# A change to a kernel

A Trainium2 kernel in raw Bass. Each change is traced through the code before it is run; then its result is given, and at the end why.

## The inputs

From the reference program:

~~~python
kernel_name = 'mk_pixart_resid_d4_seqx_r8_5deb8b'
~~~

The reference program's inputs, by name, type and shape:

~~~text
x: float32 [4, 512, 128]
ctx_1024: float32 [4, 77, 128]
condB_tau: float32 [4]
fside_BxS2_0: float32 [4, 77]
condB_pt: float32 [4]
_lenS2: int32 [4]
L0_xcond_Wq: float32 [128, 128]
L0_xcond_bq: float32 [128]
L0_xcond_Wk: float32 [128, 128]
L0_xcond_bk: float32 [128]
L0_xcond_Wv: float32 [128, 128]
L0_xcond_bv: float32 [128]
L0_xcond_Wo: float32 [128, 128]
L0_xcond_bo: float32 [128]
L0_ffn_router_w: float32 [128, 16]
L0_ffn_router_b: float32 [16]
L0_ffn_w1: float32 [16, 128, 256]
L0_ffn_b1: float32 [16, 256]
L0_ffn_w2: float32 [16, 256, 128]
L0_ffn_b2: float32 [16, 128]
L1_xcond_Wq: float32 [128, 128]
L1_xcond_bq: float32 [128]
L1_xcond_Wk: float32 [128, 128]
L1_xcond_bk: float32 [128]
L1_xcond_Wv: float32 [128, 128]
L1_xcond_bv: float32 [128]
L1_xcond_Wo: float32 [128, 128]
L1_xcond_bo: float32 [128]
L1_ffn_Wr: float32 [128, 8]
L1_ffn_br: float32 [8]
L1_ffn_W1: float32 [8, 128, 256]
L1_ffn_b1: float32 [8, 256]
L1_ffn_W2: float32 [8, 256, 128]
L1_ffn_b2: float32 [8, 128]
L2_xcond_W_a: float32 [128, 128]
L2_xcond_W_c: float32 [128, 256]
L2_ffn_in_proj_w: float32 [384, 128]
L2_ffn_in_proj_b: float32 [384]
L2_ffn_out_w: float32 [128, 128]
L2_ffn_out_b: float32 [128]
L2_ffn_ln1_g: float32 [128]
L2_ffn_ln1_b: float32 [128]
L2_ffn_router_w: float32 [8, 128]
L2_ffn_router_b: float32 [8]
L2_ffn_w1: float32 [8, 128, 128]
L2_ffn_b1: float32 [8, 128]
L2_ffn_w2: float32 [8, 128, 128]
L2_ffn_b2: float32 [8, 128]
L2_ffn_ln2_g: float32 [128]
L2_ffn_ln2_b: float32 [128]
L3_xcond_Wq: float32 [128, 128]
L3_xcond_bq: float32 [128]
L3_xcond_Wk: float32 [128, 128]
L3_xcond_bk: float32 [128]
L3_xcond_Wv: float32 [128, 128]
L3_xcond_bv: float32 [128]
L3_xcond_Wo: float32 [128, 128]
L3_xcond_bo: float32 [128]
L3_ffn_gate_w: float32 [16, 128]
L3_ffn_gate_bias: float32 [16]
L3_ffn_w1: float32 [16, 64, 128]
L3_ffn_w2: float32 [16, 128, 64]
L3_ffn_w3: float32 [16, 64, 128]
L3_ffn_ws1: float32 [64, 128]
L3_ffn_ws2: float32 [128, 64]
L3_ffn_ws3: float32 [64, 128]
~~~

## The kernel

This version passes the check below. Parts that the changes do not touch are left out, as marked.

~~~python
from contextlib import ExitStack
import numpy as np
import concourse.bass as bass
from concourse import mybir
from concourse.alu_op_type import AluOpType as ALU
F32 = mybir.dt.float32
BF16 = mybir.dt.bfloat16
U32 = mybir.dt.uint32
I32 = mybir.dt.int32
ACT = mybir.ActivationFunctionType
AX = mybir.AxisListType
P = 128
NB = 4
SQ = 512
TPB = SQ // P
NT = NB * TPB
SK = 77
CK = NB * SK
NH = 16
DK = P // NH
NG = 4
HPG = NH // NG
PAIRS = NH // 2
EPS = 1e-5
ATT_SCALE = float(np.float32(1.0) / np.sqrt(np.float32(DK)))
BIG = 1e30
WINDOW, DEV_POW, MASKED = 16.0, 128.0, 1e9
ATTN, MOE, LOCAL, MHA, GLU = "attn", "moe", "local", "mha", "glu"
LAYERS = [ATTN, MOE, ATTN, MOE, LOCAL, MHA, ATTN, GLU]
NL = len(LAYERS)
ATTN_NO = {0: 0, 2: 1, 6: 2}
EXPERTS = {1: 16, 3: 8, 5: 8, 7: 16}
HIDDEN_CHUNKS = {1: 2, 3: 2, 5: 1}
GLU_PAIRS = 9
ROWS = {}
ROWS_N = 0
# ... lines 37 to 41 left out
CONSTS = {}
CONSTS_N = 0
# ... lines 44 to 47 left out
COLS = {}
COLS_N = 0
# ... lines 50 to 53 left out
WIDE = ("wide0", "wide1")
SMALL = ("small0", "small1")
ACC = ("acc0", "acc1")
BANK = {"wide0": 0, "wide1": 2, "small0": 4, "small1": 5, "acc0": 6, "acc1": 7}
def num_row(h):
    return 32 * (h % 4) + 8 * ((h // 4) % 2) + 16 * (h // 8)
class Slots:
    def __init__(self, made, read):
        self.made, self.read = made, read
        self.uses = dict.fromkeys(BANK, 0)
        self.turn = {}
        self.where = {}
    def take(self, job, kind):
        turn = self.turn.get(kind, 0)
        self.turn[kind] = turn + 1
        slot = kind[turn % len(kind)]
        self.uses[slot] += 1
        self.where[job] = (slot, self.uses[slot])
        return slot
    def before(self, job):
        slot, n = self.where[job]
        return (self.read[slot], n - 1) if n > 1 else None
    def is_made(self, job):
        slot, n = self.where[job]
        return self.made[slot], n
    def is_read(self, job):
        slot, n = self.where[job]
        return self.read[slot], n
    def bank(self, job):
        return BANK[self.where[job][0]]
def build(nc, A, out):
    with ExitStack() as ctx:
        def sb(name, shape, dt=F32):
            return ctx.enter_context(nc.sbuf_tensor("s_" + name, shape, dt))
        def sem(name):
            return ctx.enter_context(nc.semaphore(name))
        PS = ctx.enter_context(nc.psum_tensor("psum_all", [P, 8, 512], F32))
        X = sb("x_resid", [P, NT, P])
        XN = sb("x_normed", [P, NT, P])
        XT = sb("x_turned", [P, NB, SQ])
        consts = sb("consts", [P, CONSTS_N])
        rows = sb("rows", [P, ROWS_N])
        cols = sb("cols", [P, COLS_N])
        ctxT = sb("ctxT", [P, CK])
        ctxN = sb("ctxN", [SK, NB, P])
        wattn = sb("wattn", [P, 3, 4, P])
        arena = sb("arena", [P, 8192])
        w1 = {1: arena[:, 0:4096].rearrange("p (e h) -> p e h", e=16)}
        w2 = {1: arena[:, 4096:8192].rearrange("p (e c d) -> p e c d", e=16, c=2)}
        w1[3] = sb("w1_3", [P, 8, 256])
        w2[3] = sb("w2_3", [P, 8, 2, P])
        w1[5] = sb("w1_5", [P, 8, P])
        w2[5] = sb("w2_5", [P, 8, 1, P])
        w1[7], w3_7, w2[7] = (arena[:, 1152 * j:1152 * j + 1152].rearrange("p (e c) -> p e c", e=GLU_PAIRS)
                              for j in range(3))
        b2 = {1: sb("b2_1", [16, P]), 3: sb("b2_3", [8, P]), 5: sb("b2_5", [8, P])}
        router = sb("router", [P, 16 + 8 + 8 + 16])
        rw = {1: router[:, 0:16], 3: router[:, 16:24], 5: router[:, 24:32], 7: router[:, 32:48]}
        wloc = sb("wloc", [P, 3, P])
        win5 = sb("win5", [P, 4 * P])
        QKV = arena[:, 0:6144].rearrange("p (t s c) -> p t s c", t=NB, s=TPB)
        H5 = sb("h5", [P, NT, P])
        PV5 = w1[3][:, :, :].rearrange("p e c -> p (e c)")
        LCTX = w2[3][:, :, :, :].rearrange("p e c d -> p (e c d)").rearrange("p (t j d) -> p t j d", t=NB, j=TPB)
        stats = sb("stats", [P, TPB, 6])
        mv = sb("mv", [P, 2, TPB, 2])
        vare = sb("vare", [P, 2, TPB])
        rstd = sb("rstd", [P, 2, TPB])
        mhalf = sb("minus_half", [P, TPB])
        KS1 = sb("ks1", [P, NH, CK], BF16)
        KS2 = sb("ks2", [P, NH, CK], BF16)
        att = sb("att", [P, 6, SQ])
        spare = att[:, :, :].rearrange("p a b -> p (a b)")
        kf, kr = spare[:, 0:CK], spare[:, CK:2 * CK]
        kparts = spare[:, 2 * CK:2 * CK + 3 * CK // 2].bitcast(BF16).rearrange("p (j s) -> p j s", j=3)
        KB = spare[:, 1078:1078 + 3 * HPG * CK // 2].bitcast(BF16).rearrange("p (j h s) -> p j h s", j=3, h=HPG)
        keep = spare[:, 0:CK].rearrange("p (b s) -> p b s", b=NB)
        negm = spare[:, CK:2 * CK].rearrange("p (b s) -> p b s", b=NB)
        Eloc = spare[:, 2 * CK:3 * CK]
        Gc = spare[0:SK, 3 * CK:3 * CK + NB * P].rearrange("p (b d) -> p b d", b=NB)
        m5 = spare[:, 1536:2560].rearrange("p (a b c) -> p a b c", a=2, b=2)
        V2 = sb("v2", [SK, NB, NH, 32])
        tscale = sb("tscale", [P, NB])
        QS = 3
        qf = sb("qf", [P, SQ])
        qr = sb("qr", [P, SQ])
        qparts = sb("qparts", [P, 3, SQ], BF16)
        T1 = sb("t1", [P, QS, NG, SQ], BF16)
        T2 = sb("t2", [P, QS, NG, SQ], BF16)
        nmx = sb("nmx", [P, 2, TPB, NH])
        nmxh = sb("nmxh", [P, TPB, NH], BF16)
        nmx2 = sb("nmx2", [P, 2, TPB, 2 * NH])
        ES = 3
        HS = 3
        hT = sb("hT", [P, HS, 2, SQ])
        Eexp = hT[0:SK, :, :, :]
        gl = hT
        PROD = (arena[:, 6144:8192], hT[:, 0:2, :, :].rearrange("p a b c -> p (a b c)"))
        drow = hT[0:1, 0, :, :].rearrange("p a b -> p (a b)")[:, 0:3 * CK].rearrange("p (j s) -> p j s", j=3)
        dparts = hT[0:1, 1, 0, 0:3 * CK // 2].bitcast(BF16).rearrange("p (j s) -> p j s", j=3)
        LPT = T1[:, 0:2, :, :].rearrange("p a b c -> p (a b c)").bitcast(F32).rearrange("p (b c) -> p b c", b=NB)
        LS = (T2[:, 0:2, :, :].rearrange("p a b c -> p (a b c)").bitcast(F32)[:, 0:NB * TPB * SK]
              .rearrange("p (b i s) -> p b i s", b=NB, i=TPB))
        C = sb("combine", [P, NT, 16])
        cT = sb("cT", [64, 2, SQ])
        cT7 = cT[:, 0, :].bitcast(BF16).rearrange("p (a b) -> p a b", a=2)
        lg = sb("lg", [P, TPB, 16])
        v8 = sb("v8", [P, TPB, 8])
        i8 = sb("i8", [P, TPB, 8], U32)
        if8 = sb("if8", [P, TPB, 8])
        oh = sb("oh", [P, TPB, 4, 16])
        r16 = sb("r16", [P, 4, TPB, 16])
        g8 = sb("g8", [P, TPB, 8])
        r1 = sb("r1", [P, 4, TPB])
        lrow = sb("lrow", [P, 6, NB])
        leni = sb("leni", [P, NB], I32)
        gau = sb("gau", [SK, 3, NB])
        c7h = sb("c7h", [P, 2, TPB, 16], BF16)
        c7 = sb("c7", [P, 2, TPB, 64])
        pick7 = sb("pick7", [64, GLU_PAIRS * P], BF16)
        ident = consts[:, 0:128]
        def const(name, n=P):
            a, b = CONSTS[name]
            return consts[0:n, a:b]
        def row(name, n=P):
            a, b = ROWS[name]
            return rows[0:n, a:b]
        def col(name, j=0):
            a = COLS[name][0] + j
            return cols[:, a:a + 1]
        slots = Slots({s: sem(f"made_{s}") for s in BANK}, {s: sem(f"read_{s}") for s in BANK})
        s_x = [sem(f"x_loaded{b}") for b in range(NB)]
        s_dl = sem("delta_loaded")
        s_kw = sem("context_and_key_weights_loaded")
        s_c = sem("consts_loaded")
        s_rows = sem("rows_loaded")
        s_pick = sem("picks_ready")
        s_ob = sem("out_bias_added")
        s_w = {k: sem(f"weights_loaded_{k}") for k in ("a", "m1", "m3", "m5", "m7", "loc")}
        s_out = sem("out_written")
        s_stat = sem("mean_var_ready")
        s_vare = sem("var_eps_ready")
        s_rstd = sem("rstd_ready")
        s_xn = sem("normed_ready")
        s_bo = sem("bo_added")
        s_pool0 = sem("pool_consts_ready")
        s_ones = sem("dve_consts_ready")
        s_delta = sem("delta_parts_ready")
        s_drow = sem("delta_rows_placed")
        s_kb = sem("k_blocks_ready")
        s_ks1 = [sem(f"ks1_placed{a}") for a in range(3)]
        s_ks = [sem(f"ks2_placed{a}") for a in range(3)]
        s_v2 = sem("v2_ready")
        s_q3 = sem("q_parts_ready")
        s_t1 = [sem(f"t1_placed{u}") for u in range(12)]
        s_t2 = [sem(f"t2_placed{u}") for u in range(12)]
        s_nmx = sem("max_ready")
        s_prod = sem("att_out_ready")
        s_lr = sem("logits_ready")
        s_le = sem("logit_exps_ready")
        s_cw = sem("combine_ready")
        s_sil = sem("silu_ready")
        s_glu = sem("glu_hidden_ready")
        s_lg = sem("gauss_arg_ready")
        s_ge = sem("gauss_ready")
        s_gc = sem("gauss_context_ready")
        s_ls = sem("local_scores_ready")
        s_lx = sem("local_exps_ready")
        s_lp = sem("local_probs_ready")
        s_p5 = sem("qk_products_ready")
        s_s5 = sem("mha_shifted_ready")
        s_e5 = sem("mha_exps_ready")
        s_c5 = sem("mha_ctx_ready")
        s_h5 = sem("h_ready")
        s_pin = sem("qkv_ready")
        s_actc = sem("act_chain")
        s_dve = [sem(f"dve_chain{i}") for i in range(NL + 1)]
        s_pv = sem("values_summed")
        s_yglu = sem("glu_summed")
        units = [(L, b) for L in range(NL) for b in range(NB)]
        attn_units = [(L, b) for L, b in units if LAYERS[L] == ATTN]
        n_attn = {u: i for i, u in enumerate(attn_units)}
        moe_units = [(L, b) for L, b in units if LAYERS[L] in (MOE, MHA, GLU)]
        n_moe = {u: i for i, u in enumerate(moe_units)}
        exp_units = [u for u in moe_units if LAYERS[u[0]] == MOE]
        n_exp = {u: i for i, u in enumerate(exp_units)}
        def steps_of(L):
            return PAIRS if LAYERS[L] == ATTN else GLU_PAIRS if LAYERS[L] == GLU else EXPERTS[L]
        def following(u):
            L, b = u
            if b < NB - 1:
                return (L, b + 1)
            return (L + 1, 0) if L + 1 < NL and LAYERS[L + 1] not in (LOCAL, MHA) else None
        def ahead(u, n):
            L, b = u
            v = (L, b + n) if b + n < NB else (L + 1, b + n - NB)
            return v if v[0] < NL and LAYERS[v[0]] == ATTN else None
        PLACES = {
            "pe": {"stats": 0, "norm": 0, "front": 1, "turn": 0, "Q": 2, "M0": 0, "M1": 1, "M2": 2, "M3": 3, "MT": 5, "R": 3, "CT": 7},
            "dve": {"stats": 6, "norm": 7, "front": 0, "turn": 0, "Q": 2, "M0": 0, "M1": 1, "M2": 2, "M3": 3, "MT": 3, "R": 3, "CT": 6},
            "act": {"stats": 0, "norm": 0, "front": 2, "turn": 1, "Q": 3, "M0": 0, "M1": 0, "M2": 0, "M3": 0, "MT": 6, "R": 3, "CT": 7},
        }
        DIVIDE_AT, OUT_AT, ADD_AT = 3, 6, 7
        def plan(u, engine):
            L, b = u
            todo = []
            v = following(u)
            if v:
                todo += [(stage, *v) for stage in (("M0", "M1", "M2", "M3", "MT") if LAYERS[v[0]] == ATTN
                                                   else ("front", "R", "CT"))]
            v = ahead(u, 2)
            if v:
                todo += [(stage, *v) for stage in ("front", "Q")]
            v = ahead(u, 3)
            if v:
                todo += [("stats", *v), ("norm", *v)]
            if L + 1 < NL and LAYERS[L + 1] == LOCAL and b:
                todo += [("front", L + 1, b - 1)]
            todo = [(PLACES[engine]["turn" if x[0] == "front" and LAYERS[x[1]] == ATTN else x[0]], *x) for x in todo]
            todo.sort(key=lambda x: x[0])
            todo = [(x[0] * steps_of(u[0]) // 8, *x[1:]) for x in todo]
            if LAYERS[L] == GLU and engine != "pe":
                todo = [(x[0] + (x[1] == "R"), *x[1:]) for x in todo]
            return todo
        BEFORE = ([(stage, 0, 0) for stage in ("keys", "stats", "norm", "front", "Q", "values")]
                  + [(stage, 0, 1) for stage in ("stats", "norm", "front")]
                  + [(stage, 0, 0) for stage in ("M0", "M1", "M2", "M3", "MT")]
                  + [("Q", 0, 1), ("stats", 0, 2), ("norm", 0, 2)])
        norms = [("in", L, b) for stage, L, b in BEFORE if stage == "stats"]
        for L, b in units:
            if LAYERS[L] == LOCAL:
                if b == 0:
                    norms += [("in", L, NB - 1)]
                continue
            if LAYERS[L] == MHA and b == 0:
                norms += [("in", L, c) for c in range(NB)] + [("ln1", L, c) for c in range(NB)]
            norms += [("in", *v) for _, stage, *v in plan((L, b), "dve")
                      if stage == "stats" or stage == "front" and LAYERS[v[0]] != MHA and LAYERS[v[0]] != ATTN]
            if LAYERS[L] == MHA:
                norms.append(("ln2", L, b))
        n_in = {x[1:]: i + 1 for i, x in enumerate(x for x in norms if x[0] == "in")}
        def values_summed(eng, n):
            u, p = divmod(n, PAIRS)
            g = p // 2
            if g % 2:
                eng.wait_ge(*slots.is_made(("PV", *attn_units[u], g // 2)))
            else:
                eng.wait_ge(s_pv, 2 * u + g // 2 + 1)
        def glu_summed(eng, n):
            b, p = divmod(n, GLU_PAIRS)
            if p < GLU_PAIRS - 1:
                eng.wait_ge(s_yglu, (GLU_PAIRS - 1) * b + p + 1)
            else:
                eng.wait_ge(*slots.is_made(("Y", 7, b)))
        block = ctx.enter_context(nc.Block())
        @block.tensor
        def _(pe):
            def start(job, kind):
                slots.take(job, kind)
                w = slots.before(job)
                if w:
                    pe.wait_ge(*w)
                return slots.bank(job)
            def finish(job, ins):
                ins.then_inc(slots.is_made(job)[0], 1)
            def have(job):
                pe.wait_ge(*slots.is_read(job))
            def turn(job, src, ready, value):
                pe.wait_ge(ready, value)
                k = start(job, SMALL)
                for i in range(TPB):
                    mm = pe.transpose(PS[:, k, 128 * i:128 * i + 128], src[:, i, :], ident)
                finish(job, mm)
            def front(L, b):
                turn(("T", L, b), XN[:, TPB * b:TPB * b + TPB, :], s_xn, n_in[L, b])
            def keys(a):
                if a:
                    pe.wait_ge(s_w["a"], 16 * 3)
                else:
                    pe.wait_ge(s_kw, 16 * 2)
                k = start(("K", a), SMALL)
                finish(("K", a), pe.matmul(PS[:, k, 0:CK], wattn[:, a, 1, :], ctxT[:, :], start=True, stop=True))
            def values(a):
                k = start(("V", a), SMALL)
                for b in range(NB):
                    mm = pe.matmul(PS[0:SK, k, 128 * b:128 * b + 128], ctxT[:, SK * b:SK * b + SK],
                                   wattn[:, a, 2, :], start=True, stop=True)
                finish(("V", a), mm)
            def k_prep(a):
                keys(a)
                values(a)
            def project_q(L, b):
                have(("T", L, b))
                k = start(("Q", L, b), SMALL)
                finish(("Q", L, b), pe.matmul(PS[:, k, :], wattn[:, ATTN_NO[L], 0, :], XT[:, b, :],
                                              start=True, stop=True))
            def max_scores(L, b, i):
                u = n_attn[L, b]
                if i == 0:
                    pe.wait_ge(s_t1[u], 16 * 12)
                    pe.wait_ge(s_ks1[ATTN_NO[L]], 16 * 12)
                    pe.wait_ge(s_drow, 16 * 3)
                    pe.wait_ge(s_pool0, 4)
                for g in range(NG):
                    k = start(("M", L, b, i, g), SMALL)
                    o = PS[:, k, 0:HPG * SK].rearrange("p (h s) -> p h s", h=HPG)
                    finish(("M", L, b, i, g),
                           pe.matmul(o, T1[:, u % QS, g, 128 * i:128 * i + 128],
                                     KS1[:, HPG * g:HPG * g + HPG, SK * b:SK * b + SK], start=True, stop=True))
            def turn_max(L, b):
                u = n_attn[L, b]
                pe.wait_ge(s_nmx, u + 1)
                k = start(("MT", L, b), SMALL)
                for i in range(TPB):
                    mm = pe.transpose(PS[0:2 * NH, k, 128 * i:128 * i + 128], nmx2[:, u % 2, i, :], ident)
                finish(("MT", L, b), mm)
            def attn_unit(L, b, hook):
                u = n_attn[L, b]
                def scores(p):
                    k = start(("S", L, b, p), WIDE)
                    for y in range(2):
                        h = 2 * p + y
                        keys = slice(SK * b, SK * b + SK)
                        pe.matmul(PS[0:SK, k + y, :], KS1[:, h, keys], T1[:, u % QS, h // HPG, :],
                                  start=True, stop=False)
                        mm = pe.matmul(PS[0:SK, k + y, :], KS2[:, h, keys], T2[:, u % QS, h // HPG, :],
                                       start=False, stop=True)
                    finish(("S", L, b, p), mm)
                have(("MT", L, b))
                pe.wait_ge(s_t2[u], 16 * 12)
                pe.wait_ge(s_ks[ATTN_NO[L]], 16 * 12)
                pe.wait_ge(s_pick, 1)
                pe.wait_ge(s_v2, ATTN_NO[L] + 1)
                scores(0)
                scores(1)
                for p in range(PAIRS):
                    if p % 2:
                        g = p // 2
                        if g % 2 == 0:
                            k = start(("PV", L, b, g // 2), ACC)
                        have(("S", L, b, p - 1))
                        have(("S", L, b, p))
                        for j in range(HPG):
                            mm = pe.matmul(PS[32 * j:32 * j + 32, k, :], V2[:, b, HPG * g + j, :],
                                           Eexp[:, (PAIRS * u + p - 1 + j // 2) % ES, j % 2, :],
                                           start=(g % 2 == 0), stop=(g % 2 == 1))
                        if g % 2:
                            finish(("PV", L, b, g // 2), mm)
                        else:
                            mm.then_inc(s_pv, 1)
                    if p + 2 < PAIRS:
                        scores(p + 2)
                    hook(p)
            def attn_out(L, b):
                pe.wait_ge(s_prod, n_attn[L, b] + 1)
                k = start(("O", L, b), SMALL)
                for i in range(TPB):
                    mm = pe.matmul(PS[:, k, 128 * i:128 * i + 128], att[:, 5, 128 * i:128 * i + 128],
                                   wattn[:, ATTN_NO[L], 3, :], start=True, stop=True)
                finish(("O", L, b), mm)
            def route(L, b):
                have(("T2" if LAYERS[L] == MHA else "T", L, b))
                if (L, b) == (1, 0):
                    pe.wait_ge(s_w["a"], 16 * 3)
                k = start(("R", L, b), SMALL)
                for i in range(TPB):
                    mm = pe.matmul(PS[:, k, 16 * i:16 * i + EXPERTS[L]], XT[:, b, 128 * i:128 * i + 128], rw[L],
                                   start=True, stop=True)
                finish(("R", L, b), mm)
            def turn_combine(L, b):
                n = n_moe[L, b]
                pe.wait_ge(s_cw, n + 1)
                k = start(("CT", L, b), SMALL)
                for i in range(TPB):
                    if LAYERS[L] == GLU:
                        mm = pe.transpose(PS[0:64, k, 128 * i:128 * i + 128], c7[:, b % 2, i, :], ident)
                    else:
                        mm = pe.transpose(PS[0:EXPERTS[L], k, 128 * i:128 * i + 128],
                                          C[:, TPB * b + i, 0:EXPERTS[L]], ident)
                finish(("CT", L, b), mm)
            def moe_unit(L, b, hook):
                E, NC = EXPERTS[L], HIDDEN_CHUNKS[L]
                pe.wait_ge(s_w[f"m{L}"], 16 * 3)
                def hidden(e):
                    k = start(("H", L, b, e), WIDE)
                    for c in range(NC):
                        mm = pe.matmul(PS[:, k + c, :], w1[L][:, e, 128 * c:128 * c + 128], XT[:, b, :],
                                       start=True, stop=True)
                    finish(("H", L, b, e), mm)
                hidden(0)
                have(("CT", L, b))
                k = start(("B2", L, b), ACC)
                for i in range(TPB):
                    mm = pe.matmul(PS[:, k, 128 * i:128 * i + 128], cT[0:E, b % 2, 128 * i:128 * i + 128],
                                   b2[L][:, :], start=True, stop=True)
                finish(("B2", L, b), mm)
                for e in range(E):
                    if e + 1 < E:
                        hidden(e + 1)
                    k = start(("Y", L, b, e), ACC)
                    have(("H", L, b, e))
                    hs = (E * b + e) % HS
                    for i in range(TPB):
                        for c in range(NC):
                            mm = pe.matmul(PS[:, k, 128 * i:128 * i + 128],
                                           hT[:, hs, c, 128 * i:128 * i + 128],
                                           w2[L][:, e, c, :], start=(c == 0), stop=(c == NC - 1))
                    finish(("Y", L, b, e), mm)
                    hook(e)
            def glu_unit(L, b, hook):
                pe.wait_ge(s_w["m7"], 16 * 3)
                pe.wait_ge(s_pick, 2)
                def hidden(p):
                    k = start(("H", L, b, p), WIDE)
                    pe.matmul(PS[:, k, :], w1[7][:, p, :], XT[:, b, :], start=True, stop=True)
                    finish(("H", L, b, p),
                           pe.matmul(PS[:, k + 1, :], w3_7[:, p, :], XT[:, b, :], start=True, stop=True))
                    k = start(("CB", L, b, p), SMALL)
                    finish(("CB", L, b, p), pe.matmul(PS[:, k, :], pick7[:, 128 * p:128 * p + 128],
                                                      cT7[:, b % 2, :], start=True, stop=True))
                have(("CT", L, b))
                hidden(0)
                for step in range(1, GLU_PAIRS + 1):
                    if step < GLU_PAIRS:
                        hidden(step)
                    p = step - 1
                    if p == 0:
                        k = start(("Y", L, b), ACC)
                    have(("CB", L, b, p))
                    for i in range(TPB):
                        mm = pe.matmul(PS[:, k, 128 * i:128 * i + 128], gl[:, (GLU_PAIRS * b + p) % 3, 1, 128 * i:128 * i + 128],
                                       w2[7][:, p, :], start=(p == 0 and i == 0), stop=(p == GLU_PAIRS - 1),
                                       skip_group_check=True)
                    if p == GLU_PAIRS - 1:
                        finish(("Y", L, b), mm)
                    else:
                        mm.then_inc(s_yglu, 1)
                    hook(p)
            def local_layer(L):
                pe.wait_ge(s_w["loc"], 16)
                k = start(("E4",), SMALL)
                finish(("E4",), pe.matmul(PS[:, k, 0:CK], wloc[:, 0, :], ctxT[:, :], start=True, stop=True))
                for b in range(NB):
                    if b == NB - 1:
                        front(L, b)
                    have(("T", L, b))
                    have(("E4",))
                    k = start(("LS", b), SMALL)
                    for i in range(TPB):
                        mm = pe.matmul(PS[:, k, SK * i:SK * i + SK], XT[:, b, 128 * i:128 * i + 128],
                                       Eloc[:, SK * b:SK * b + SK], start=True, stop=True)
                    finish(("LS", b), mm)
                for b in range(NB):
                    pe.wait_ge(s_lp, b + 1)
                    k = start(("LT", b), SMALL)
                    for i in range(TPB):
                        mm = pe.transpose(PS[0:SK, k, 128 * i:128 * i + 128], LS[:, b, i, :], ident)
                    finish(("LT", b), mm)
                pe.wait_ge(s_gc, 1)
                for b in range(NB):
                    have(("LT", b))
                    k = start(("LC", b), SMALL)
                    finish(("LC", b), pe.matmul(PS[:, k, :], Gc[:, b, :], LPT[0:SK, b, :],
                                                start=True, stop=True))
                for b in range(NB):
                    have(("LC", b))
                    k = start(("LO", b), SMALL)
                    for i in range(TPB):
                        o = PS[:, k, 128 * i:128 * i + 128]
                        pe.matmul(o, hT[:, b % HS, b // HS, 128 * i:128 * i + 128], wloc[:, 1, :],
                                  start=True, stop=False)
                        mm = pe.matmul(o, XT[:, b, 128 * i:128 * i + 128], wloc[:, 2, :], start=False, stop=True)
                    finish(("LO", b), mm)
            def mha_layer(L):
                for b in range(NB):
                    front(L, b)
                pe.wait_ge(s_w["m5"], 16 * 3)
                for b in range(NB):
                    have(("T", L, b))
                for i in range(TPB):
                    for b in range(NB):
                        k = start(("QKV", b, i), SMALL)
                        finish(("QKV", b, i), pe.matmul(PS[:, k, 0:3 * P], XT[:, b, 128 * i:128 * i + 128],
                                                        win5[:, 0:3 * P], start=True, stop=True))
                pe.wait_ge(s_c5, TPB)
                for b in range(NB):
                    k = start(("AT", b), SMALL)
                    for i in range(TPB):
                        mm = pe.transpose(PS[:, k, 128 * i:128 * i + 128], LCTX[:, b, i, :], ident)
                    finish(("AT", b), mm)
                    have(("AT", b))
                    k = start(("AO", b), SMALL)
                    for i in range(TPB):
                        mm = pe.matmul(PS[:, k, 128 * i:128 * i + 128],
                                       hT[:, b % HS, b // HS, 128 * i:128 * i + 128],
                                       win5[:, 3 * P:4 * P], start=True, stop=True)
                    finish(("AO", b), mm)
                    if b == NB - 2:
                        mha_front(L, 0)
                route(L, 0)
                turn_combine(L, 0)
            def mha_front(L, b):
                turn(("T2", L, b), H5[:, TPB * b:TPB * b + TPB, :], s_h5, b + 1)
            def stage_of(stage, L, b):
                if stage in ("stats", "norm"):
                    pass
                elif stage == "keys":
                    pe.wait_ge(s_c, 16 * 2)
                    keys(0)
                elif stage == "values":
                    values(0)
                elif stage == "front":
                    (mha_front if LAYERS[L] == MHA else front)(L, b)
                elif stage == "Q":
                    project_q(L, b)
                elif stage == "MT":
                    turn_max(L, b)
                elif stage == "R":
                    route(L, b)
                elif stage == "CT":
                    turn_combine(L, b)
                else:
                    max_scores(L, b, int(stage[1]))
            for x in BEFORE:
                stage_of(*x)
            for n, (L, b) in enumerate(units):
                if LAYERS[L] == LOCAL:
                    if b == 0:
                        local_layer(L)
                    continue
                if LAYERS[L] == MHA and b == 0:
                    mha_layer(L)
                todo = plan((L, b), "pe")
                prev = units[n - 1] if n and LAYERS[units[n - 1][0]] == ATTN else None
                def hook(step):
                    for at, *x in todo:
                        if at == step:
                            stage_of(*x)
                    if step == OUT_AT and prev:
                        attn_out(*prev)
                    if step == 3 and (L, b) == (1, 2):
                        k_prep(1)
                    if step == 3 and (L, b) == (3, 1):
                        k_prep(2)
                {ATTN: attn_unit, MOE: moe_unit, MHA: moe_unit, GLU: glu_unit}[LAYERS[L]](L, b, hook)
        @block.vector
        def _(dve):
            count = [0] * (NL + 1)
            stage = [0]
            routing = []
            def link(ins):
                j = stage[0]
                count[j] += 1
                ins.then_inc(s_dve[j], 1)
                dve.wait_ge(s_dve[j], count[j])
            def made(job):
                dve.wait_ge(*slots.is_made(job))
                return slots.bank(job)
            def read(job, ins):
                ins.then_inc(slots.is_read(job)[0], 1)
            def settled(job):
                dve.wait_ge(*slots.is_read(job))
            def norm_stats(which, L, b, src):
                n = norms.index((which, L, b))
                if n >= 1:
                    dve.wait_ge(s_stat, n)
                for i in range(TPB):
                    ins = dve.bn_stats(stats[:, i, :], src[:, i, :])
                link(ins)
                for i in range(TPB):
                    ins = dve.bn_aggr(mv[:, n % 2, i, :], stats[:, i, :])
                ins.then_inc(s_stat, 1)
            def norm_apply(which, L, b, src, dst):
                n = norms.index((which, L, b))
                dve.wait_ge(s_stat, n + 1)
                dve.wait_ge(s_rstd, n + 1)
                for i in range(TPB):
                    ins = dve.tensor_scalar(dst[:, i, :], src[:, i, :], mv[:, n % 2, i, 0:1], rstd[:, n % 2, i:i + 1],
                                            ALU.subtract, ALU.mult)
                if which == "in":
                    ins.then_inc(s_xn, 1)
                else:
                    link(ins)
            def tiles(t, b):
                return t[:, TPB * b:TPB * b + TPB, :]
            def front_stats(L, b):
                if L == 0:
                    dve.wait_ge(s_x[b], 16)
                norm_stats("in", L, b, tiles(X, b))
            def front_apply(L, b):
                norm_apply("in", L, b, tiles(X, b), tiles(XN, b))
            def front(L, b):
                front_stats(L, b)
                front_apply(L, b)
            def delta_parts():
                link(dve.tensor_scalar(drow[:, 1, :], drow[:, 0, :], ATT_SCALE, None, ALU.mult))
                link(dve.tensor_copy(dparts[:, 0, :], drow[:, 1, :]))
                link(dve.tensor_tensor(drow[:, 2, :], drow[:, 1, :], dparts[:, 0, :], ALU.subtract))
                link(dve.tensor_copy(dparts[:, 1, :], drow[:, 2, :]))
                dve.tensor_tensor(dparts[:, 2, :], drow[:, 2, :], dparts[:, 1, :], ALU.subtract).then_inc(s_delta, 1)
            def keys(a):
                k = made(("K", a))
                read(("K", a), dve.tensor_scalar(kf[:, :], PS[:, k, 0:CK], col(f"bk{a}"), None, ALU.add))
                settled(("K", a))
                link(dve.tensor_copy(kparts[:, 0, :], kf[:, :]))
                link(dve.tensor_tensor(kr[:, :], kf[:, :], kparts[:, 0, :], ALU.subtract))
                link(dve.tensor_copy(kparts[:, 1, :], kr[:, :]))
                link(dve.tensor_tensor(kparts[:, 2, :], kr[:, :], kparts[:, 1, :], ALU.subtract))
                if a:
                    dve.wait_ge(s_ks1[a - 1], 16 * 12)
                    dve.wait_ge(s_ks[a - 1], 16 * 12)
                mask = const("head_mask")
                for j in range(3):
                    for h in range(HPG):
                        ins = dve.tensor_scalar(KB[:, j, h, :], kparts[:, j, :], mask[:, h:h + 1], None, ALU.mult)
                ins.then_inc(s_kb, 1)
            def values(a):
                k = made(("V", a))
                dve.wait_ge(s_pool0, 3)
                v = PS[0:SK, k, :].rearrange("s (b h d) -> s b h d", b=NB, h=NH)
                bias = row(f"bv{a}", SK).rearrange("s (h d) -> s h d", h=NH)
                for half in range(2):
                    for sub in range(2):
                        hs = slice(8 * half + 4 * sub, 8 * half + 4 * sub + 4)
                        c0 = 16 * half + 8 * sub
                        for b in range(NB):
# ... lines 680 to 683 left out
            def k_prep(a):
                keys(a)
                values(a)
# ... lines 687 to 705 left out
            def max_scores(L, b, i):
                u = n_attn[L, b]
                if u >= 1 and i == 0:
                    dve.wait_ge(s_nmx, u)
                for g in range(NG):
                    job = ("M", L, b, i, g)
                    k = made(job)
                    read(job, dve.tensor_reduce(nmx[:, u % 2, i, HPG * g:HPG * g + HPG],
                                                PS[:, k, 0:HPG * SK].rearrange("p (h s) -> p h s", h=HPG),
                                                AX.X, ALU.max, negate=True))
            def max_parts(L, b):
                u = n_attn[L, b]
                settled(("M", L, b, TPB - 1, NG - 2))
                settled(("M", L, b, TPB - 1, NG - 1))
                m = nmx[:, u % 2, :, :]
                link(dve.tensor_copy(nmxh[:, :, :], m))
                dve.tensor_copy(nmx2[:, u % 2, :, 0:NH], nmxh[:, :, :])
                dve.tensor_tensor(nmx2[:, u % 2, :, NH:2 * NH], m, nmxh[:, :, :], ALU.subtract).then_inc(s_nmx, 1)
            def join_heads(L, b):
                u = n_attn[L, b]
                low, high = const("low_rows"), const("high_rows")
                jb = ("PV", L, b, 1)
                settled(("PV", L, b, 0))
                k = made(jb)
                dve.scalar_tensor_tensor(att[:, 2, :], PS[:, k, :], low, att[:, 0, :], ALU.mult, ALU.add)
                read(jb, dve.scalar_tensor_tensor(att[:, 3, :], PS[:, k, :], high, att[:, 1, :], ALU.mult, ALU.add))
            def divide_heads(L, b):
                u = n_attn[L, b]
                settled(("PV", L, b, 1))
                link(dve.reciprocal(att[:, 4, :], att[:, 2, :]))
                link(dve.stream_shuffle(att[:, 2, :], att[:, 4, :], [(i + 16) % 32 for i in range(32)]))
                dve.tensor_tensor(att[:, 5, :], att[:, 3, :], att[:, 2, :], ALU.mult).then_inc(s_prod, 1)
            def add_out(L, b):
                k = made(("O", L, b))
                dve.wait_ge(s_bo, n_attn[L, b] + 1)
                x = tiles(X, b)
                read(("O", L, b), dve.tensor_tensor(x, PS[:, k, :].rearrange("p (i d) -> p i d", i=TPB), x, ALU.add))
                settled(("O", L, b))
            def spread(ap, n):
                return ap.unsqueeze(len(ap.shape)).to_broadcast(list(ap.shape) + [n])
            def over(ap, n):
                return ap.unsqueeze(1).to_broadcast([ap.shape[0], n] + list(ap.shape[1:]))
            def top(values, n=16):
                for i in range(TPB):
                    ins = dve.max(v8[:, i, :], values[:, i, 0:n])
                link(ins)
                for i in range(TPB):
                    ins = dve.max_index(i8[:, i, :], v8[:, i, :], values[:, i, 0:n])
                link(ins)
                link(dve.tensor_copy(if8[:, :, :], i8[:, :, :]))
            def chosen(dst, K, n):
                io = const("iota16")[:, 0:n]
                for i in range(TPB):
                    ins = dve.tensor_tensor(oh[:, i, 0:K, 0:n], over(io, K), spread(if8[:, i, 0:K], n), ALU.is_equal)
                link(ins)
                for i in range(TPB):
                    ins = dve.tensor_reduce(dst[:, i, :], oh[:, i, 0:K, 0:n].rearrange("p k e -> p e k"), AX.X, ALU.add)
                link(ins)
            def logits_of(L, b):
                k = made(("R", L, b))
                E = EXPERTS[L]
                z = PS[:, k, 0:16 * TPB].rearrange("p (i e) -> p i e", i=TPB)[:, :, 0:E]
                read(("R", L, b), dve.tensor_tensor(lg[:, :, 0:E], z, over(row(f"rb{L}"), TPB), ALU.add))
                settled(("R", L, b))
                return lg[:, :, 0:E]
            def route_moe(L, b):
                E = EXPERTS[L]
# ... lines 773 to 792 left out
            def route_mha(L, b):
                E = EXPERTS[L]
                n = n_moe[L, b]
                z = logits_of(L, b)
                top(z, E)
                yield
                link(dve.tensor_tensor(r1[:, 2, :], if8[:, :, 0], if8[:, :, 1], ALU.max))
                dve.tensor_tensor(tiles(C, b)[:, :, 0:E], over(const("iota16")[:, 0:E], TPB), spread(r1[:, 2, :], E),
                                  ALU.is_equal).then_inc(s_cw, 1)
                dve.wait_ge(s_cw, n + 1)
# ... lines 803 to 839 left out
            def moe_unit(L, b, hook):
                dst = H5 if L == 5 else X
                E = EXPERTS[L]
# ... lines 843 to 865 left out
            def glu_unit(L, b, hook):
                for p in range(GLU_PAIRS):
                    x = (GLU_PAIRS * b + p) % 3
                    n = GLU_PAIRS * b + p
                    dve.wait_ge(s_sil, n + 1)
                    k = made(("H", L, b, p))
# ... lines 872 to 966 left out
                def finish_h(b):
                    h = tiles(H5, b)
                    norm_apply("ln1", L, b, h, h)
                    link(dve.tensor_tensor(h, h, over(row("ln1_g"), TPB), ALU.mult))
                    dve.tensor_tensor(h, h, over(row("ln1_b"), TPB), ALU.add).then_inc(s_h5, 1)
                    dve.wait_ge(s_h5, b + 1)
# ... lines 973 to 984 left out
            def stage_of(stage, L, b):
# ... lines 986 to 1001 left out
                elif stage == "R":
                    routing[:] = [{MOE: route_moe, MHA: route_mha, GLU: route_glu}[LAYERS[L]](L, b)]
                    next(routing[0], None)
                elif stage != "CT":
                    max_scores(L, b, int(stage[1]))
            stage[0] = NL
# ... lines 1008 to 1015 left out
            for n, (L, b) in enumerate(units):
# ... lines 1017 to 1021 left out
                if LAYERS[L] == MHA and b == 0:
                    mha_layer(L)
                todo = plan((L, b), "dve")
                prev = units[n - 1] if n and LAYERS[units[n - 1][0]] == ATTN else None
                if prev:
                    join_heads(*prev)
                def hook(step):
                    if step == ADD_AT and prev:
                        add_out(*prev)
                    if routing:
                        next(routing[0], None)
                    for at, *x in todo:
                        if at == step:
                            stage_of(*x)
                    if step == DIVIDE_AT and prev:
                        divide_heads(*prev)
                    if step == 3 and (L, b) == (1, 2):
                        k_prep(1)
                    if step == 3 and (L, b) == (3, 1):
                        k_prep(2)
                    if step == 3 and (L, b) == (3, 2):
                        window_prep()
                if LAYERS[L] == ATTN:
# ... lines 1045 to 1049 left out
        def _(act):
            chain = [0]
            def made(job):
                act.wait_ge(*slots.is_made(job))
                return slots.bank(job)
            def read(job, ins):
                ins.then_inc(slots.is_read(job)[0], 1)
            def move(job, dst, src):
                k = made(job)
                read(job, nc.scalar.copy(dst, src(k)))
            def front(L, b):
                move(("T", L, b), XT[:, b, :], lambda k: PS[:, k, :])
            def place_max(L, b):
                u = n_attn[L, b]
                move(("MT", L, b), T2[96:128, u % QS, :, :],
                     lambda k: PS[0:2 * NH, k, :].unsqueeze(1).to_broadcast([2 * NH, NG, SQ]))
            def attn_unit(L, b, hook):
                u = n_attn[L, b]
                for p in range(PAIRS):
                    k = made(("S", L, b, p))
                    if PAIRS * u + p >= ES:
                        values_summed(act, PAIRS * u + p - ES)
                    read(("S", L, b, p), nc.scalar.activation(Eexp[:, (PAIRS * u + p) % ES, :, :], PS[0:SK, k:k + 2, :], ACT.Exp))
                    hook(p)
            def part_heads(L, b):
                u = n_attn[L, b]
                k = made(("PV", L, b, 0))
                if u:
                    act.wait_ge(*slots.is_read(("PV", *attn_units[u - 1], 1)))
                nc.scalar.mul(att[:, 0, :], PS[:, k, :], const("high_rows"))
                read(("PV", L, b, 0), nc.scalar.mul(att[:, 1, :], PS[:, k, :], const("low_rows")))
            def route(L, b):
                E = EXPERTS[L]
                if LAYERS[L] == GLU:
                    act.wait_ge(s_cw, n_moe[L, b])
                    k = made(("R", L, b))
                    read(("R", L, b), nc.scalar.activation(r16[:, 0, :, :], PS[:, k, 0:16 * TPB].rearrange("p (i e) -> p i e", i=TPB),
                                                           ACT.Sigmoid))
                elif LAYERS[L] == MOE:
                    act.wait_ge(s_lr, n_exp[L, b] + 1)
                    nc.scalar.activation(r16[:, 2, :, 0:E], r16[:, 0, :, 0:E], ACT.Exp).then_inc(s_le, 1)
            def turn_combine(L, b):
                if LAYERS[L] == GLU:
                    move(("CT", L, b), cT7[:, b % 2, :], lambda k: PS[0:64, k, :])
                else:
                    move(("CT", L, b), cT[0:EXPERTS[L], b % 2, :], lambda k: PS[0:EXPERTS[L], k, :])
            def moe_unit(L, b, hook):
                E, NC = EXPERTS[L], HIDDEN_CHUNKS[L]
                for e in range(E):
                    k = made(("H", L, b, e))
                    n = E * b + e
                    if n >= HS:
                        act.wait_ge(*slots.is_made(("Y", L, (n - HS) // E, (n - HS) % E)))
                    for c in range(NC):
                        ins = nc.scalar.activation(hT[:, n % HS, c, :], PS[:, k + c, :], ACT.Relu if L == 3 else ACT.Gelu,
                                                   bias=col(f"b1_{L}", NC * e + c))
                    read(("H", L, b, e), ins)
                    hook(e)
            def glu_unit(L, b, hook):
                for p in range(GLU_PAIRS):
                    n = GLU_PAIRS * b + p
                    k = made(("H", L, b, p))
                    if n >= 3:
                        m = n - 3
                        act.wait_ge(*slots.is_read(("CB", L, m // GLU_PAIRS, m % GLU_PAIRS)))
                    nc.scalar.activation(gl[:, n % 3, 0, :], PS[:, k, :], ACT.Silu).then_inc(s_sil, 1)
                    hook(p)
# ... lines 1117 to 1132 left out
            def mha_layer(L):
                for b in range(NB):
                    front(L, b)
                for j in range(TPB):
                    act.wait_ge(s_s5, j + 1)
                    sc = m5[:, j % 2, 0, :]
                    nc.scalar.activation(sc, sc, ACT.Exp, scale=ATT_SCALE).then_inc(s_e5, 1)
                for b in range(NB):
                    move(("AT", b), hT[:, b % HS, b // HS, :], lambda k: PS[:, k, :])
                    if b == NB - 2:
                        move(("T2", L, 0), XT[:, 0, :], lambda k: PS[:, k, :])
                turn_combine(L, 0)
            def stage_of(stage, L, b):
                if stage == "front":
                    move(("T2" if LAYERS[L] == MHA else "T", L, b), XT[:, b, :], lambda k: PS[:, k, :])
                elif stage == "MT":
                    place_max(L, b)
                elif stage == "R":
                    route(L, b)
                elif stage == "CT":
                    turn_combine(L, b)
            act.wait_ge(s_c, 16 * 2)
# ... lines 1155 to 1163 left out
            act.wait_ge(s_rows, 16 * 4)
            nc.scalar.copy(pick7[:, :], H5[0:64, 0:GLU_PAIRS, :].rearrange("p a b -> p (a b)")).then_inc(s_pick, 1)
            for n, (L, b) in enumerate(units):
                if b == 0 and L:
# ... lines 1168 to 1175 left out
                if LAYERS[L] == MHA and b == 0:
                    mha_layer(L)
                todo = plan((L, b), "act")
                prev = units[n - 1] if n and LAYERS[units[n - 1][0]] == ATTN else None
                def hook(step):
                    for at, *x in todo:
                        if at == step:
                            stage_of(*x)
                    if step == 5 and LAYERS[L] == ATTN:
                        part_heads(L, b)
                {ATTN: attn_unit, MOE: moe_unit, MHA: moe_unit, GLU: glu_unit}[LAYERS[L]](L, b, hook)
# ... lines 1187 to 1227 left out
        def _(sp):
# ... lines 1229 to 1237 left out
            sp.dma_start(leni[:, :], A["lens"].partition_broadcast(P)).then_inc(s_rows, 16)
            sp.dma_start(H5[0:64, 0:GLU_PAIRS, :], A["pick_pair"]).then_inc(s_rows, 16)
            for b in range(1, NB):
                sp.dma_start(X[:, TPB * b:TPB * b + TPB, :], xd[:, TPB * b:TPB * b + TPB, :]).then_inc(s_x[b], 16)
            def place(dst, src, done):
                for g in range(NG):
                    sp.dma_start(dst(g), src(g)).then_inc(done, 16)
            def place_keys(K, parts, done):
                for q, part in enumerate(parts):
                    place(lambda g: K[32 * q:32 * q + 32, HPG * g:HPG * g + HPG, :],
                          lambda g: KB[32 * g:32 * g + 32, part, :, :], done)
            def place_queries(u, T, parts, done):
                for q, part in enumerate(parts):
                    place(lambda g: T[32 * q:32 * q + 32, u % QS, g, :],
                          lambda g: qparts[32 * g:32 * g + 32, part, :], done)
            def place_k(a):
                sp.wait_ge(s_kb, a + 1)
                place_keys(KS1, (0, 0, 0), s_ks1[a])
                if a == 0:
                    sp.wait_ge(s_q3, 1)
                    place_queries(0, T2, (0, 1, 0), s_t2[0])
                place_keys(KS2, (1, 1, 2), s_ks[a])
            def place_q(u):
                sp.wait_ge(s_q3, u + 1)
                place_queries(u, T1, (0, 1, 2), s_t1[u])
                place_queries(u, T2, (0, 1, 0), s_t2[u])
# ... lines 1264 to 1295 left out
def constants():
    r = np.arange(P)
    c = np.zeros((P, CONSTS_N), np.float32)
    def put(name, v):
        a, b = CONSTS[name]
        c[:, a:b] = v
# ... lines 1302 to 1308 left out
    put("iota_col", r[:, None])
    pick = np.zeros((64, GLU_PAIRS, P), np.float32)
    for p in range(GLU_PAIRS - 1):
        for half in range(2):
            for part in range(3):
                pick[16 * part + 2 * p + half, p, 64 * half:64 * half + 64] = 1
    pick[48, GLU_PAIRS - 1, :] = 1
    return c, pick
def lay_out(i):
    f = {k: np.asarray(v) for k, v in i.items()}
    A = {}
# ... lines 1320 to 1346 left out
    for n in (1, 3):
        w = np.concatenate([f[f"L3_ffn_w{n}"].reshape(16 * 64, P).T, f[f"L3_ffn_ws{n}"].T, pad], 1)
        A[f"w{n}_7"] = w.reshape(P, GLU_PAIRS, P)
    w = np.concatenate([f["L3_ffn_w2"].transpose(0, 2, 1).reshape(16 * 64, P), f["L3_ffn_ws2"].T, pad.T], 0)
    A["w2_7"] = w.reshape(GLU_PAIRS, P, P).transpose(1, 0, 2)
    cols = [f[f"L{L}_xcond_b{n}"][:, None] for n in "qk" for L in (0, 1, 3)]
    cols += [f["L0_ffn_b1"].reshape(32, P).T, f["L1_ffn_b1"].reshape(16, P).T, f["L2_ffn_b1"].T]
# ... lines 1354 to 1359 left out
def kernel(**inputs):
# ... lines 1361 to 1366 left out
    args = {k[3:]: nc.dram_tensor(k, v.shape, _mybir.dt.from_np(v.dtype), kind="ExternalInput").ap()
            for k, v in arrays.items()}
    out = nc.dram_tensor("out_0", (NB * SQ, P), F32, kind="ExternalOutput").ap()
# ... lines 1370 to 1373 left out
~~~

## The check

Each version is built for the chip and then run in the instruction-level simulator with its race detector on. The run must end, and the outputs must be finite and agree with the reference within bounds. A version can fail by a data race, a semaphore race, a deadlock, NaN or inf, wrong values, a read of memory that it has not written, or a refusal by the build. The simulator fills memory that was never written with NaN and refuses most reads of bytes that still belong to an earlier tile.

## Change 1, to the kernel above

~~~diff
--- before.py
+++ after.py
@@ -473,10 +473,10 @@
                                                       cT7[:, b % 2, :], start=True, stop=True))
                 have(("CT", L, b))
                 hidden(0)
-                for step in range(1, GLU_PAIRS + 1):
-                    if step < GLU_PAIRS:
-                        hidden(step)
-                    p = step - 1
+                hidden(1)
+                for p in range(GLU_PAIRS):
+                    if p + 2 < GLU_PAIRS:
+                        hidden(p + 2)
                     if p == 0:
                         k = start(("Y", L, b), ACC)
                     have(("CB", L, b, p))
~~~

### Trace

1. One hunk, in `glu_unit` on the tensor queue. `hidden(1)` is added before the loop. The loop becomes `for p in range(GLU_PAIRS)`, and each trip issues `hidden(p + 2)` while `p + 2 < 9`, where it issued `hidden(p + 1)`. Touched: H jobs on WIDE (banks 0-1, 2-3), CB jobs on SMALL (banks 4, 5), the turn order of the SMALL ring, and the timing against `hook(p)`.

2. Trip bounds. p=0 issues hidden(2), p=6 issues hidden(8), and p=7 and p=8 issue none, so 0..8 are each issued once. `k` for Y is set at p == 0, and `hidden` has its own local `k`. Indices are legal.

3. Is `gl` overwritten too early? There are three slots, n % 3. Y(n-3) is issued before hidden(n), and the Trainium skill says matmuls start and complete in program order, so H(n) and CB(n) being made still implies that Y(n-3) is done. ACT also waits on the read of CB(n-3) before its Silu. This is closed by ring depth 3.

4. WIDE: hidden(2) waits for the read of H(0), and hidden(p+2) for H(p). The vector engine waits `s_sil` at n+1 before it takes H(p). Its reading lines are left out, but it needs no later Y than p-3 under step 3's order. No cycle appears here.

5. SMALL is also used by hook jobs, so the turn order must be rebuilt. Hook places on the tensor queue for GLU: front 1*9//8 = 1, R 27//8 = 3, CT 63//8 = 7. ACT: front 18//8 = 2, R 3+1 = 4, CT 7. Unit (7,1), new order: CB0, CB1, CB2, CB3, T, CB4, CB5, R, CB6, CB7, CB8, CT. Each job waits for the read of the job two before it.

6. Can those waits be met in (7,1)? T waits CB2; ACT meets T in hook(2), after Silu 2. R waits CB4; ACT meets R in hook(4), after Silu 4. CB5 waits T and CB7 waits R, both already reachable. CT waits CB7; ACT meets CT in hook(7), after Silu 7. On ACT's side the order holds. Where the vector loop calls its hook is left out, so nothing is concluded about that side.

7. Unit (7,0) differs: `prev` is (6,3), an attention unit, so `if step == OUT_AT and prev: attn_out(*prev)` takes one SMALL slot at step 6. New order at the end: trip 6 issues hidden(8), hence CB8, then Y6, then O in the hook; trip 7 issues Y7, then CT. The tail is CB7, CB8, O, CT, so CT shares its slot with CB8. Before the change the tail was CB7, O, CB8, CT, and CT waited for the read of O.

8. Who reads CB8? ACT's printed loop never reads CB, GpSimd cannot access PSUM by the Trainium skill, and the tensor engine's `have(("CB", L, b, p))` treats the read as the hidden product being ready. That leaves the vector engine, at its trip p=8. That trip begins with `dve.wait_ge(s_sil, n + 1)`, a wait for 9 in unit (7,0).

9. Who raises `s_sil` to 9? ACT's Silu at p=8. ACT runs `nc.scalar.activation(gl[:, n % 3, 0, :] ... ACT.Silu).then_inc(s_sil, 1)` and then `hook(p)`. At p=7 `s_sil` reaches 8, and hook(7) runs `turn_combine(7, 1)`, whose `move` starts with `made(job)`, a wait on ACT's own queue for CT(7,1). Silu 8 stands behind that wait.

10. Is the ring closed? ACT waits for CT to be made. The tensor queue, in hook(7), waits in `start(("CT", L, b), SMALL)` for the read of CB8. The vector engine cannot read CB8 until `s_sil` is 9. `s_sil` reaches 9 only after ACT passes its wait for CT. `following((7, 0))` is (7, 1), so CT is in both plans at 7. No other increment can stand in, since the read of that slot's previous use is exactly CB8.

11. Weighing: `gl`, the WIDE banks and the printed side of (7,1) hold. The cycle in (7,0) involves three in-order queues and does not depend on timing, so it is met on every schedule, before any output of the last layer. The forecast is a deadlock.

Verdict before the run: it deadlocks (chance of passing: 4 in 100).

### Result

The version deadlocked.

~~~text
DeadlockException: Deadlock detected!
simulate(): machine quiescent with 34 timeline(s) still parked — deadlock:
  core 0 I-3771: parked on SemWait { wait: SyncWait { sync_type: semaphore, id: 109, ant_name: Some("read_small1"), wait_mode: sem_ge_imm, wait_value: Some(172), wait_reg: None }, receive_overhead_ns: 29 }
  core 0 I-7392: parked on SemWait { wait: SyncWait { sync_type: semaphore, id: 176, ant_name: Some("silu_ready"), wait_mode: sem_ge_imm, wait_value: Some(9), wait_reg: None }, receive_overhead_ns: 11 }
  core 0 I-8817: parked on SemWait { wait: SyncWait { sync_type: semaphore, id: 103, ant_name: Some("made_small1"), wait_mode: sem_ge_imm, wait_value: Some(173), wait_reg: None }, receive_overhead_ns: 8 }
[cut]
~~~

## Trying a fix

Step 10 found it: the tensor queue holds `read_small1` 172 (CB8), the vector engine `silu_ready` 9, ScalarE `made_small1` 173 (CT). ScalarE must issue Silu 8 before waiting for CT; delaying its CT stage by one GLU step keeps the two-step lead.

~~~diff
--- before.py
+++ after.py
@@ -274,5 +274,5 @@
             todo = [(x[0] * steps_of(u[0]) // 8, *x[1:]) for x in todo]
             if LAYERS[L] == GLU and engine != "pe":
-                todo = [(x[0] + (x[1] == "R"), *x[1:]) for x in todo]
+                todo = [(x[0] + (x[1] in ("R", "CT")), *x[1:]) for x in todo]
             return todo
         BEFORE = ([(stage, 0, 0) for stage in ("keys", "stats", "norm", "front", "Q", "values")]
~~~

ScalarE now meets CT in hook(8), so Silu 8 lets the vector engine read CB8 and the tensor queue issue CT. The next unit needs CT only after that. Stages T, R and O were already passed in (7,0), and `gl` keeps its program order. The vector engine's CT stage moves too, but is likely empty. Remaining risk lies in left-out vector waits and in races hidden behind the deadlock; both seem small. Chance of passing: 91 in 100.

The patched version passed the check.

The run confirms that the two-step lead passes once ScalarE meets CT at step 8; the patched version was not run on a chip. The patch cures the fault. It puts ScalarE's CT copy after Silu 8 instead of before it, also in (7,1) and (7,2), where no O job shifts the ring and CT waits only for CB7. That the vector engine's CT stage is empty is inferred: the printed last branch, `elif stage != "CT":`, passes it over, but branches before it are left out. No other place to mend shows.

## Why change 1 failed

The rule comes from the code: queues run in order, and a ring slot may be reused only after its last read, so that read must not need work queued behind the new job, or behind a wait for it on another queue. Before the change O stood between CB7 and CB8, and CT waited for O, whose read needs no ninth Silu. The Trainium skill's page on debugging hangs lists unsatisfiable semaphore waits as a cause, so a chip would hang too (not run).

The trace in hindsight. The forecast was right, and steps 7 to 10 decided it; they hold. Step 8 named the vector engine as reader of CB8 by elimination, since those lines are left out; the wait in the message supports it. Step 6 left the vector side of (7,1) open. The patched version, which keeps the changed loop, shows that it does not hang there when CT stands one place later on the ScalarE and vector queues; the failing version never got that far. Steps 3 and 4 lean on the same unprinted vector lines, and the pass supports them for the simulator only. No second fault showed.

To carry over. When a loop over a shared slot ring issues work one trip earlier, rebuild the ring order per unit, including a job only one unit inserts, and check that the consumer on another in-order queue does not meet a job before the work that frees its slot.
